# A change to a kernel

A Trainium2 kernel in raw Bass for eight cores. Each change is traced through the code before it is run; then its result is given, and at the end why.

## The inputs

From the reference program:

~~~python
kernel_name = 'mk_recurrent_d1_jaxref_1024_700f85'
~~~

The reference program's inputs, by name, type and shape, before any split over the cores:

~~~text
L0_attn_hidden_states: float32 [16, 2048, 1024]
L0_attn_Wq: float32 [1024, 1024]
L0_attn_Wk: float32 [1024, 1024]
L0_attn_Wv: float32 [1024, 1024]
L0_attn_Wc: float32 [1024, 1024]
L0_attn_terrace_mix: float32 [64]
L0_attn_index_decays: float32 [16, 64]
L0_attn_mega_decays: float32 [16]
L0_ffn_w_gate: int32 [3072, 1024]
L0_ffn_w_up: int32 [3072, 1024]
L0_ffn_w_down: int32 [1024, 3072]
~~~

## The kernel

This version passes the check below. Parts that the changes do not touch are left out, as marked.

~~~python
import numpy as np
import ml_dtypes
import concourse.bass as bass
import concourse.mybir as mybir
from concourse.bass_utils import run_bass_kernel_spmd
F32 = mybir.dt.float32
BF16 = mybir.dt.bfloat16
I32 = mybir.dt.int32
U8 = mybir.dt.uint8
AF = mybir.ActivationFunctionType
ALU = mybir.AluOpType
AXX = mybir.AxisListType.X
bf = ml_dtypes.bfloat16
NB, L, D, H, DH, SEG, R, NCH, FF = 2, 2048, 1024, 16, 64, 64, 32, 16, 3072
EPS_LN = 1e-5
EPS_W = 1e-5
NEG = -1e30
LN2 = 0.6931471805599453
C_TANH = 1.0 / 254.0
C_OUT = 0.5 / 127.0 ** 3
NHC = 24
PERM = [15 - j // 2 if j % 2 == 0 else j // 2 for j in range(16)]
POS = {c: j for j, c in enumerate(PERM)}
UNITS = [(0, 0, "W", 0, 0), (1, 1, "H", 15, 0), (2, 2, "H", 1, 0), (3, 0, "H", 15, 1), (4, 1, "H", 14, 0),
# ... lines 25 to 29 left out
UNIT_AT = {u[0]: u for u in UNITS}
PIECES = [u for u in UNITS if u[2] != "T"]
NPC = len(PIECES)
PIDX = {(k, c, a): x for x, (h, sl, k, c, a) in enumerate(PIECES)}
G_END = (PIDX[("H", 3, 0)] + 1, NPC)
CW = 576
def pcs_table():
    out = []
    for pos in range(16):
        c = PERM[pos]
        for part, k0, k1 in ((0, 0, min(8, c)), (1, 8, c)):
            for g in range(4):
                if k0 + g < k1:
                    out.append((pos, part, g, k0 // 4, (k1 - k0 - g + 3) // 4, k0 + g))
        if c > 0:
            out.append((pos, 2, (c - 1) % 4, (c - 1) // 4, 0, c - 1))
        out.append((pos, 3, c % 4, c // 4, 1, c))
    return out
PCS = pcs_table()
PCS_END = [max(x for x, u in enumerate(PCS) if u[2] == g) for g in range(4)]
E_OFF = {c: 64 * c * (c - 1) for c in range(16)}
E_LEN = 64 * 16 * 15
def piece_span(c, part):
    return (0, min(1024, 128 * c)) if part == 0 else (1024, 128 * c - 1024)
def vw_table():
    out = []
    for m in range(16):
        out.append((1, m, max(16, 2 * m + 1), 7 + m // 2, 9 + m // 2))
    for m in range(8):
        out.append((0, m, 0 if m == 0 else 2 * m + 1, 17 + m // 2, 23 + m // 4))
    return out
VW = vw_table()
NVW = len(VW)
NVB = 8
NWG = 4
SH = 12
HS_PCS = (31, 32, 34, 35)
HS_PCE, HS_W, HS_WE = 4, 5, 6
HS_KVE = (25, 17)
HS_Y = (28, 20)
HS_YE = (29, 21)
class Chain:
    def __init__(self, eng, sem):
        self.eng, self.sem, self.n = eng, sem, 0
        self.at = (sem, 0)
    def did(self, inst, sem=None, count=0):
        if sem is None:
            self.n += 1
            sem, count = self.sem, self.n
        inst.then_inc(sem, 1)
        self.at = (sem, count)
    def ready(self):
        self.after(self.at)
    def after(self, at):
        if at[1] > 0:
            self.eng.wait_ge(*at)
class K:
    def __init__(self):
# ... lines 88 to 90 left out
        self._alloc_psum()
        names = ["bar", "const", "su_a", "su_v", "su_p", "vself", "aself", "pself",
                 "wv", "wvr", "wst", "wc", "cl", "cs0", "cs1", "cs2", "cs3", "cd0", "cd1", "cd2", "cd3",
                 "st", "mv", "rs", "lnx", "lntr", "lncp", "xns",
# ... lines 95 to 101 left out
        self.sem = {n: nc.alloc_semaphore("s_" + n) for n in names}
    def _declare_io(self):
        nc = self.nc
        t = lambda n, s, d, k: nc.dram_tensor(n, s, d, kind=k).ap()
# ... lines 106 to 136 left out
        self.vD = t("vD", [NB, 8, 128, NCH * 128], BF16, i)
        self.yD = t("yD", [NB, 8, 128, L], BF16, i)
        self.gD = t("gD", [NB, L, D], BF16, i)
    def _alloc_sbuf(self):
        nc = self.nc
        A = lambda n, s, d: nc.alloc_sbuf_tensor(n, s, d).ap()
        self.id_sb = A("id_sb", [128, 128], BF16)
        self.half_sb = A("half_sb", [128, 2], F32)
        self.hm_sb = A("hm_sb", [128, SEG], BF16)
        self.hu_sb = A("hu_sb", [128, 128], BF16)
        self.wm0_sb = A("wm0_sb", [128, 192], BF16)
        self.wm_sb = A("wm_sb", [128, 192], BF16)
        self.zero_sb = A("zero_sb", [128, 128], BF16)
        self.tw_col = A("tw_col", [128, 1], F32)
        self.omt = A("omt", [128, SEG], F32)
        self.eid2 = A("eid2", [128, 2 * H], F32)
        self.T4 = A("T4", [128, H * 128], BF16)
        self.Call = A("Call", [128, 3 * CW], BF16)
        self.nm = [A("nm%d" % i, [128, 48], F32) for i in range(2)]
        self.acc = [A("acc%d" % i, [128, 64], F32) for i in range(2)]
        self.nmin = A("nmin", [128, 8], F32)
        self.diff = [A("diff%d" % i, [128, 24], F32) for i in range(2)]
        self.f = [A("f%d" % i, [128, 24], F32) for i in range(2)]
        self.facc = A("facc", [128, 24], F32)
        self.fr = A("fr", [128, 24], F32)
        self.rr = A("rr", [128, 16], F32)
        self.rt = [A("rt%d" % i, [128, 8], F32) for i in range(2)]
        SIZE = 201472
        pool = A("pool", [128, SIZE], U8)
        views = {BF16: pool.bitcast(BF16), F32: pool.bitcast(F32)}
        width = {BF16: 2, F32: 4}
        self.at = 0
        def carve(n, dt):
            o = self.at // width[dt]
            self.at += n * width[dt]
            assert self.at <= SIZE, (self.at, SIZE)
            return views[dt][:, o:o + n]
        self.at = 16 * 1024
        self.tmr_sb = carve(SEG, F32)
        self.idc_sb = carve(H, F32)
        self.idr_sb = carve(H * SEG, F32)
        self.mdr_sb = carve(H, F32)
        self.pw_sb = carve(128, F32)
        self.bd_sb = carve(128, F32)
        self.lnm = carve(H, F32)
        self.mega = carve(H, F32)
        self.eid1 = carve(H, F32)
        self.sh = carve(H, F32)
        self.d0 = carve(512, F32)
        self.d1 = carve(512, F32)
        self.norm = carve(512, F32)
        self.tpow = [carve(128, F32) for _ in range(2)]
        self.tnrm = carve(128, F32)
        assert self.at <= 40 * 1024
        self.at = 0
        self.xf = [carve(D, F32) for _ in range(8)]
        self.tf = [carve(D, F32) for _ in range(2)]
        self.wc_sb = carve(8 * D, BF16)
        self.at = 40 * 1024
        self.wv_sb = carve(8 * D, BF16)
        self.yf = [carve(8 * 512, BF16) for _ in range(2)]
        self.gf = [carve(D, BF16) for _ in range(4)]
        assert self.at <= 84736
        self.at = 84736
        self.wqk_sb = [carve(2 * D, BF16) for _ in range(8)]
        x_at = self.at
        self.xin = [carve(D, F32) for _ in range(6)]
        self.xn = carve(8 * L, BF16)
        self.q_st = [carve(L // 2, BF16) for _ in range(2)]
        self.qt_st = [carve(L // 2, BF16) for _ in range(2)]
        self.k_st = [carve(L // 2, BF16) for _ in range(2)]
        self.kt_st = [carve(L // 2, BF16) for _ in range(2)]
        self.v_st = [carve(D, BF16) for _ in range(3)]
        self.bn = carve(4 * 12, F32)
        self.mv = [carve(8, F32) for _ in range(2)]
        self.rstd = [carve(4, F32) for _ in range(2)]
        self.nmr = [carve(4, F32) for _ in range(2)]
        self.xt = [carve(D, BF16) for _ in range(1)]
        self.at = 80 * 1024
        self.xt.append(carve(D, BF16))
        self.at = 0
        self.qd = [carve(L, BF16) for _ in range(2)]
        self.kd = [carve(L, BF16) for _ in range(2)]
        self.qtd = [carve(L, BF16) for _ in range(2)]
        self.kt = [carve(L, BF16) for _ in range(2)]
        self.v = [carve(L, BF16) for _ in range(2)]
        self.E = carve(E_LEN + 384, BF16)
        self.Ew = carve(16 * 256, BF16)
        self.Ews = [carve(1024, BF16) for _ in range(2)]
        assert self.at <= 85 * 1024
        self.EwT = carve(6 * 768, BF16)
        self.pcs_sb = carve(512, BF16)
        self.w2 = carve(1024, BF16)
        self.vwb = [carve(1024, BF16) for _ in range(NVB)]
        self.kv_sb = [carve(512, BF16) for _ in range(2)]
        self.y_st = [carve(512, BF16) for _ in range(2)]
        assert self.at <= x_at
        self.at = x_at
        self.xb = carve(8 * 512, BF16)
        self.wgu = [carve(2048, BF16) for _ in range(NWG)]
        self.wd = carve(NHC * 512, BF16)
        self.h = carve(NHC * 512, BF16)
        self.th = [carve(512, F32) for _ in range(2)]
        self.t2 = carve(512, F32)
        self.ag = carve(512, F32)
        self.g_st = [carve(512, BF16) for _ in range(2)]
    def _alloc_psum(self):
        nc = self.nc
        P = lambda n, s, d: nc.alloc_psum_tensor(n, s, d).ap()
        self.ps_s = P("ps_s", [128, 2048], F32)
        self.ps_xy = P("ps_xy", [128, 1024], F32)
        self.ps_pm = P("ps_pm", [128, 1024], F32)
        self.ps_x, self.ps_y = self.ps_xy[:, 0:512], self.ps_xy[:, 512:1024]
        self.ps_p, self.ps_m = self.ps_pm[:, 0:512], self.ps_pm[:, 512:1024]
        self.slot = [self.ps_s[:, 0:1024], self.ps_s[:, 1024:2048]]
        self.ps_mb = self.ps_m.bitcast(BF16)
        self.ps_pb = self.ps_p.bitcast(BF16)
        self.ring = (self.slot[0], self.slot[1], self.ps_p)
    def barrier(self, e, k):
        e.drain().then_inc(self.sem["bar"], 1)
        e.wait_ge(self.sem["bar"], 5 * (k + 1))
    def build(self):
        with self.nc.Block() as blk:
            @blk.tensor
            def _(t):
                self.pe_program(t)
            @blk.vector
            def _(v):
                self.dve_program(v)
            @blk.scalar
            def _(s):
                self.act_program(s)
            @blk.gpsimd
            def _(g):
                self.pool_program(g)
            @blk.sync
            def _(sy):
                self.sp_program(sy)
        return self.nc
    def wtile(self, kk):
        return (kk // 2) * 512 + (kk % 2) * 192
    def dup(self, t):
        return t.unsqueeze(2).broadcast_to([128, t.shape[1], 2])
    def pool_program(self, g):
        s = self.sem
        g.memset(self.zero_sb, 0.0).then_inc(s["su_p"], 1)
        g.memset(self.Call, 0.0).then_inc(s["su_p"], 1)
        g.wait_ge(s["x3"], 16)
        for p in range(8):
            if p == 1:
                g.wait_ge(s["x5"], 16)
            if p >= 2:
                g.wait_ge(s["lnx"], 4 + p)
            g.dma_start(out=self.wqk_sb[p], in_=self.wqkT[p]).then_inc(s["wp%d" % p], 16)
        g.wait_ge(s["lnx"], NCH)
        g.dma_start(out=self.wv_sb, in_=self.wvT).then_inc(s["wv"], 16)
        for b in range(NB):
            if b > 0:
                self.pool_out(g, b - 1)
            g.wait_ge(s["lntr"], NCH * (b + 1))
            for par in range(2):
                g.memset(self.Ews[par], 0.0)
            g.memset(self.Ew, 0.0).then_inc(s["su_p"], 1)
            g.wait_ge(s["su_p"], 3 + b)
            self.barrier(g, 2 * b)
            self.pool_main(g, b)
            self.barrier(g, 2 * b + 1)
        self.pool_out(g, NB - 1)
    def pool_out(self, g, b):
        s = self.sem
        for lc in range(NCH):
            it = b * NCH + lc
            g.wait_ge(s["sx"], it + 1)
            g.wait_ge(s["fx%d" % (lc % 8)], 16 * (2 * b + lc // 8 + 1))
            g.tensor_tensor(out=self.xf[lc % 8], in0=self.tf[lc % 2], in1=self.xf[lc % 8],
                            op=ALU.add).then_inc(s["xo"], 1)
    def pool_gu(self, g, u):
        s = self.sem
        if u >= NWG:
            g.wait_ge(s["gu"], 2 * (u - NWG + 1))
            g.wait_ge(s["cs%d" % (u % NWG)], 16 * (u // NWG))
        g.dma_start(out=self.wgu[u % NWG], in_=self.wguT[u]).then_inc(s["lc%d" % (u % NWG)], 16)
    def pool_wd(self, g, dh):
        s = self.sem
        for q in range(4):
            if dh == 1:
                if q < 3:
                    g.wait_ge(s["wf"], q + 1)
                else:
                    g.wait_ge(s["dn"], 4)
                g.wait_ge(s["cd%d" % q], 16)
            g.dma_start(out=self.wd[:, 3072 * q:3072 * q + 3072].rearrange("p (u m) -> p u m", u=6),
                        in_=self.wdT[6 * q:6 * q + 6, :, 512 * dh:512 * dh + 512].rearrange("u p m -> p u m")
                        ).then_inc(s["pd%d" % q], 16)
    def pool_main(self, g, b):
        s = self.sem
        if b == 0:
            for u in range(NWG - 1):
                self.pool_gu(g, u)
            self.pool_wd(g, 0)
        for i in range(17):
            n = b * H + i
            for hs in range(32):
                kind, u, part = self.ffn_part(16 * i + hs // 2 - SH)
                if b == 0 and hs % 2 == 0:
                    if kind == "gu" and part == 1 and u + NWG - 1 < NHC:
                        self.pool_gu(g, u + NWG - 1)
                    if kind == "dn" and u == 3 and part == 1:
                        self.pool_wd(g, 1)
                if i < 16 and hs in (20, 22):
                    self.pool_ews(g, b, n, (hs - 20) // 2)
                if i > 0 and hs in (1, 3):
                    self.pool_ews(g, b, n - 1, 2 + hs // 2)
                if i == 16 and hs == 4:
                    g.wait_ge(s["pcs"], 4 * H * (b + 1))
                    g.dma_start(out=self.wc_sb.rearrange("p (c m) -> p c m", c=8),
                                in_=self.wcT).then_inc(s["wc"], 16)
                self.pool_ffn(g, b, i, hs)
    def ewt_at(self, n, q):
        return 768 * (q + 4 * (n % 2) if q < 2 else q)
    def pool_ews(self, g, b, n, q):
        s = self.sem
        gq = 4 * n + q
        g.wait_ge(s["rt"], 2 * n + q // 2 + 1)
        if gq - 2 >= 4 * b * H:
            g.wait_ge(s["ewt"], gq - 1)
        g.tensor_tensor(
            out=self.Ews[q % 2].rearrange("p (c m) -> p c m", c=4)[:, :, 64:256],
            in0=self.Ew[:, 1024 * q:1024 * q + 1024].rearrange("p (c m) -> p c m", c=4)[:, :, 64:256],
            in1=self.rt[q // 2][:, 4 * (q % 2):4 * (q % 2) + 4].unsqueeze(2).broadcast_to([128, 4, 192]),
            op=ALU.mult).then_inc(s["ews"], 1)
    def pool_ffn(self, g, b, i, hs):
        s = self.sem
        o = self.dn_done(i, hs)
        if o is None:
            return
        blk = o // 8
        O = 32 * b + o
        tc, dh = o % 4, (o % 8) // 4
        t0 = 512 * blk + 128 * tc
        g.wait_ge(s["g"], O + 1)
        g.dma_start(out=self.gD[b, t0:t0 + 128, 512 * dh:512 * dh + 512],
                    in_=self.g_st[o % 2]).then_inc(s["go%d" % (o % 2)], 16)
    def ffn_part(self, p):
        if p < 0 or p >= 256:
            return ("no", 0, 0)
        blk, G, q = p // 64, (p // 16 % 4) * 4 + p % 16 // 4, p % 4
        if G < 12:
            return ("gu", blk * NHC + 2 * G + q // 2, q % 2)
        return ("dn", blk * 8 + 2 * (G - 12) + q // 2, q % 2)
    def dn_done(self, i, hs):
        kind, u, part = self.ffn_part(i * 16 + hs // 2 - 1 - SH)
        return u if hs % 2 == 0 and kind == "dn" and part == 1 else None
    def sp_program(self, sy):
        s = self.sem
        for dst, src in ((self.id_sb, self.c_id), (self.tmr_sb, self.tm_row)):
            sy.dma_start(out=dst, in_=src).then_inc(s["const"], 16)
        for lc in range(6):
            self.sp_x(sy, 0, lc)
        for b in range(NB):
            if b == 0:
                self.sp_late(sy)
                self.sp_xn(sy, 0, 0)
            else:
                self.sp_out(sy, b - 1)
                sy.wait_ge(s["s"], NCH * b)
                sy.dma_start(out=self.wv_sb, in_=self.scr_v).then_inc(s["wvr"], 16)
                for p in range(4, 8):
                    self.sp_wqk(sy, p)
            for p in range(16):
                half, w = p // 8, 16 * b + p
                j = p % 2
                cols = slice(1024 * half, 1024 * half + 1024)
                sy.wait_ge(s["qe"], w + 1)
                sy.dma_start(out=self.qD[b, p % 8][:, cols], in_=self.q_st[j]).then_inc(s["sq%d" % j], 16)
                sy.dma_start(out=self.qtD[b, p % 8][:, cols], in_=self.qt_st[j]).then_inc(s["sq%d" % j], 16)
                sy.wait_ge(s["ke"], w + 1)
                sy.dma_start(out=self.kD[b, p % 8][:, cols], in_=self.k_st[j]).then_inc(s["sq%d" % j], 16)
                if p > 0:
                    self.sp_kt(sy, b, p - 1)
                if p in (1, 5, 9):
                    self.sp_xn(sy, b, (p + 3) // 4)
                if b == 0 and p >= 8:
                    sy.wait_ge(s["wp%d" % (p - 8)], 16)
                    sy.dma_start(out=self.scr_qk[p - 8], in_=self.wqk_sb[p - 8]).then_inc(s["wst"], 16)
            if b == 0:
                sy.wait_ge(s["wv"], 16)
# ... lines 424 to 443 left out
            if b == 0:
                sy.wait_ge(s["wst"], 16 * 9)
            self.barrier(sy, 2 * b)
            self.sp_main(sy, b)
            self.barrier(sy, 2 * b + 1)
        self.sp_out(sy, NB - 1)
        for k in range(8):
            sy.wait_ge(s["fo%d" % k], 32 * NB)
    def sp_late(self, sy):
        s = self.sem
        for dst, src in ((self.half_sb, self.c_half), (self.hm_sb, self.c_hm), (self.hu_sb, self.c_hu),
                         (self.wm0_sb, self.c_wm0), (self.wm_sb, self.c_wm), (self.tw_col, self.tm_col),
                         (self.idc_sb, self.idec_c), (self.idr_sb, self.idec_r),
                         (self.mdr_sb, self.mdec_r), (self.pw_sb, self.c_pw), (self.bd_sb, self.c_bd)):
            sy.dma_start(out=dst, in_=src).then_inc(s["cl"], 16)
    def sp_wqk(self, sy, p):
        sy.dma_start(out=self.wqk_sb[p], in_=self.scr_qk[p]).then_inc(self.sem["wr%d" % p], 16)
    def sp_x(self, sy, b, lc):
        s = self.sem
        sy.dma_start(out=self.xin[lc % 6],
                     in_=self.x[b, lc * 128:lc * 128 + 128, :]).then_inc(s["x%d" % (lc % 6)], 16)
    def x_count(self, b, lc):
        return b * len(range(lc % 6, NCH, 6)) + lc // 6 + 1
    def sp_xf(self, sy, b, u):
        s = self.sem
        lc = self.out_chunk(u)
        if u >= 8:
            sy.wait_ge(s["fo%d" % (u % 8)], 16 * (2 * b + u // 8))
        sy.dma_start(out=self.xf[u % 8], in_=self.x[b, lc * 128:lc * 128 + 128, :]).then_inc(s["fx%d" % (u % 8)], 16)
    def sp_gf(self, sy, b, u):
        s = self.sem
        lc = self.out_chunk(u)
        if u >= 4:
            sy.wait_ge(s["sx"], b * NCH + u - 3)
        if u == 4:
            for j in range(2):
                sy.wait_ge(s["go%d" % j], 16 * 16 * (b + 1))
        sy.dma_start(out=self.gf[u % 4], in_=self.gD[b, lc * 128:lc * 128 + 128, :]).then_inc(s["fg%d" % (u % 4)], 16)
    def out_chunk(self, u):
        return (u + 8) % 16
    def sp_yf(self, sy, b, k):
        s = self.sem
        q = (k + 2) % 4
        if k >= 2:
            sy.wait_ge(s["s"], b * NCH + 4 * (k - 1))
        if k == 2:
            sy.wait_ge(s["yo0"], 32 * (b + 1) * H)
        sy.dma_start(out=self.yf[k % 2].rearrange("p (c m) -> p c m", c=8),
                     in_=self.yD[b].rearrange("c p m -> p c m")[:, :, 512 * q:512 * q + 512]
                     ).then_inc(s["fy%d" % (k % 2)], 16)
# ... lines 494 to 510 left out
    def v_count(self, b, n, j):
        return b * len(range(j, NCH, 3)) + len(range(j, n, 3))
    def sp_xn(self, sy, b, q):
        s = self.sem
        sy.wait_ge(s["lncp"], b * NCH + 4 * q + 4)
        sy.dma_start(out=self.xnD[b, q].rearrange("p (c m) -> p c m", c=8),
                     in_=self.xn.rearrange("p (c m) -> p c m", c=8)[:, :, 512 * q:512 * q + 512]
                     ).then_inc(s["xns"], 16)
    def sp_kt(self, sy, b, p):
        s = self.sem
        sy.wait_ge(s["kte"], 16 * b + p + 1)
        cols = slice(1024 * (p // 8), 1024 * (p // 8) + 1024)
        sy.dma_start(out=self.ktD[b, p % 8][:, cols], in_=self.kt_st[p % 2]).then_inc(s["skt%d" % (p % 2)], 16)
    def sp_main(self, sy, b):
# ... lines 525 to 529 left out
        for i in range(17):
# ... lines 531 to 534 left out
            for c in range(NCH):
# ... lines 536 to 552 left out
                    sy.wait_ge(s["gu"], 2 * 4 * NHC * (b + 1))
                    for lc in range(6):
                        self.sp_x(sy, b + 1, lc)
                if i == 16 and c == 7:
                    sy.wait_ge(s["ewt"], 4 * H * (b + 1))
                    for j in range(2):
                        sy.wait_ge(s["go%d" % j], 16 * (16 * b + 12))
                    for u in range(4):
                        self.sp_gf(sy, b, u)
                if i == 16 and c == 11:
                    sy.wait_ge(s["yo1"], 32 * H * (b + 1))
                    for k in range(2):
                        self.sp_yf(sy, b, k)
    def sp_cast(self, sy, kind, u, part):
        s = self.sem
        if kind == "gu" and part == 1 and u < NHC:
            sy.wait_ge(s["lc%d" % (u % NWG)], 16 * (u // NWG + 1))
            sy.dma_start(out=self.scr_gu[u], in_=self.wgu[u % NWG]).then_inc(s["cs%d" % (u % NWG)], 16)
            if 4 <= u < 8:
                self.sp_wds(sy, u - 4, 0)
        if kind == "dn" and part == 0 and 4 <= u < 8:
            self.sp_wds(sy, u - 4, 1)
    def sp_wds(self, sy, q, dh):
        s = self.sem
        sy.wait_ge(s["pd%d" % q], 16 * (dh + 1))
        sy.dma_start(out=self.scr_wd[dh, :, 6 * q:6 * q + 6, :],
                     in_=self.wd[:, 3072 * q:3072 * q + 3072].rearrange("p (u m) -> p u m", u=6)
                     ).then_inc(s["cd%d" % q], 16)
    def sp_heads(self, sy, b, i):
        s = self.sem
        n = b * H + i
        j = i % 2
        if i >= 2:
            sy.wait_ge(s["S"], NPC * (n - 1))
        p, r0 = i // 2, 64 * (i % 2)
        for half in range(2):
            sy.dma_start(out=self.qd[j][64 * half:64 * half + 64, :],
                         in_=self.qD[b, p, r0:r0 + 64, :]).then_inc(s["ld%d" % j], 16)
            sy.dma_start(out=self.kd[j][64 * half:64 * half + 64, :],
                         in_=self.kD[b, p, r0:r0 + 64, :]).then_inc(s["ld%d" % j], 16)
    def sp_qt(self, sy, b, i):
        s = self.sem
        n = b * H + i
        j = i % 2
        p, r0 = i // 2, 64 * (i % 2)
        if i >= 2:
            sy.wait_ge(s["y"], 2 * (n - 1))
        for half in range(2):
            sy.dma_start(out=self.qtd[j][64 * half:64 * half + 64, :],
                         in_=self.qtD[b, p, r0:r0 + 64, :]).then_inc(s["lt%d" % j], 16)
        if i % 2 == 0:
            if i >= 4:
                sy.wait_ge(s["y"], 2 * (n - 2))
            sy.dma_start(out=self.kt[p % 2], in_=self.ktD[b, p]).then_inc(s["lk%d" % (p % 2)], 16)
            sy.dma_start(out=self.v[p % 2], in_=self.vD[b, p]).then_inc(s["lk%d" % (p % 2)], 16)
    def sp_gu(self, sy, b, u):
        s = self.sem
        U = 4 * NHC * b + u
        if U >= NWG:
            sy.wait_ge(s["gu"], 2 * (U - NWG + 1))
        if NHC <= U < NHC + NWG:
            sy.wait_ge(s["cs%d" % (U % NWG)], 16 * (NHC // NWG))
        sy.dma_start(out=self.wgu[U % NWG], in_=self.scr_gu[u % NHC]).then_inc(s["lw%d" % (U % NWG)], 16)
    def sp_block(self, sy, b, blk, after=None):
        s = self.sem
        if after is not None:
            sy.wait_ge(s["gu"], 2 * (4 * NHC * b + after + 1))
        sy.dma_start(out=self.xb, in_=self.xnD[b, blk]).then_inc(s["xb"], 16)
        if blk == 0 and b > 0:
            self.sp_wd(sy, b, 0, 0)
    def sp_wd(self, sy, b, blk, dh):
        s = self.sem
        B = 4 * b + blk
        for q in range(4):
            if dh == 0:
                if blk > 0 and q == 0:
                    sy.wait_ge(s["dn"], 8 * B)
            elif q < 3:
                sy.wait_ge(s["wf"], 3 * B + q + 1)
            else:
                sy.wait_ge(s["dn"], 8 * B + 4)
            if B == 1 and dh == 0:
                sy.wait_ge(s["cd%d" % q], 32)
            sy.dma_start(out=self.wd[:, 3072 * q:3072 * q + 3072].rearrange("p (u m) -> p u m", u=6),
                         in_=self.scr_wd[dh, :, 6 * q:6 * q + 6, :]).then_inc(s["wd%d" % q], 16)
    def act_program(self, a):
        s = self.sem
        ch = Chain(a, s["aself"])
        self.act_setup(a)
        for b in range(NB):
            if b == 0:
                for lc in range(8):
                    self.act_xt(a, b, lc)
            else:
                for u in range(NCH + 2):
                    if u < NCH and u % 2 == 0:
                        self.act_xt(a, b, u // 2)
                    if u >= 2:
                        self.act_ostore(a, b - 1, u - 2)
            self.act_proj(a, b)
            self.barrier(a, 2 * b)
            self.act_main(a, b)
            self.barrier(a, 2 * b + 1)
        for u in range(NCH):
            self.act_ostore(a, NB - 1, u)
    def act_ostore(self, a, b, u):
        s = self.sem
        lc = self.out_chunk(u)
        a.wait_ge(s["xo"], b * NCH + u + 1)
        a.dma_start(out=self.out[b, lc * 128:lc * 128 + 128, :], in_=self.xf[u % 8]).then_inc(s["fo%d" % (u % 8)], 16)
    def act_xt(self, a, b, lc):
        s = self.sem
        it = b * NCH + lc
        q = lc // 4
        if lc % 4 == 0:
            a.wait_ge(s["mv"], 4 * b + q + 1)
            a.activation(out=self.rstd[q % 2], in_=self.rstd[q % 2], func=AF.Sqrt).then_inc(s["rs"], 1)
        a.wait_ge(s["st"], 4 * b + q + 1)
        if it >= 2:
            a.wait_ge(s["lntr"], it - 1)
        a.activation(out=self.xt[lc % 2], in_=self.xin[lc % 6], func=AF.Identity,
                     scale=self.rstd[q % 2][:, lc % 4:lc % 4 + 1],
                     bias=self.nmr[q % 2][:, lc % 4:lc % 4 + 1]).then_inc(s["lnx"], 1)
        if 1 <= lc < 11:
            a.wait_ge(s["lnx"], it)
            a.dma_start(out=self.xin[(lc + 5) % 6],
                        in_=self.x[b, (lc + 5) * 128:(lc + 5) * 128 + 128, :]).then_inc(s["x%d" % ((lc + 5) % 6)], 16)
    def act_setup(self, a):
        s = self.sem
        a.wait_ge(s["const"], 16 * 2)
        a.activation(out=self.omt, in_=self.tmr_sb, func=AF.Sigmoid, scale=-1.0).then_inc(s["su_a"], 1)
    def act_decays(self, a):
        s = self.sem
        a.wait_ge(s["cl"], 16 * 11)
        a.activation(out=self.tw_col, in_=self.tw_col, func=AF.Sigmoid)
        a.activation(out=self.eid1, in_=self.idc_sb, func=AF.Exp)
        a.activation(out=self.idr_sb, in_=self.idr_sb, func=AF.Exp).then_inc(s["su_a"], 1)
        a.wait_ge(s["su_v"], 1)
        a.activation(out=self.mega, in_=self.lnm, func=AF.Exp).then_inc(s["su_a"], 1)
    def act_tpow(self, a, h):
        s = self.sem
        if h >= 2:
            a.wait_ge(s["su_v"], h)
        a.activation(out=self.tpow[h % 2], in_=self.pw_sb, func=AF.Exp,
                     scale=self.lnm[:, h:h + 1]).then_inc(s["su_a"], 1)
    def act_proj(self, a, b):
        s = self.sem
        for p in range(16):
            j, w = p % 2, 16 * b + p
            if p < 8:
                self.act_xt(a, b, 8 + p)
            a.wait_ge(s["qk"], 48 * b + 2 * p + 2)
            if p >= 2:
                a.wait_ge(s["sq%d" % j], 48 * (w // 2))
            a.activation(out=self.k_st[j], in_=self.unit(b, 2 * p + 1), func=AF.Copy).then_inc(s["ke"], 1)
            if p > 0:
                self.act_kt(a, b, p - 1)
        for lc in range(NCH):
            a.wait_ge(s["qk"], 48 * b + 33 + lc)
            if lc >= 3:
                a.wait_ge(s["sv%d" % (lc % 3)], 16 * self.v_count(b, lc, lc % 3))
            a.activation(out=self.v_st[lc % 3], in_=self.unit(b, 32 + lc), func=AF.Copy).then_inc(s["ve"], 1)
            if lc == 0:
                self.act_kt(a, b, 15)
            if b == 0:
                if lc == 0:
                    self.act_decays(a)
                self.act_tpow(a, lc)
    def act_kt(self, a, b, p):
        s = self.sem
        j, w = p % 2, 16 * b + p
        a.wait_ge(s["kt"], w + 1)
        if p >= 2:
            a.wait_ge(s["skt%d" % j], 16 * (w // 2))
        a.activation(out=self.kt_st[j], in_=self.ps_mb, func=AF.Copy).then_inc(s["kte"], 1)
    def unit(self, b, gi):
        return (self.slot[0], self.slot[1], self.ps_xy)[(gi + (0 if b == 0 else NCH)) % 3]
    def out_unit(self, lc):
        return (self.slot[0], self.slot[1], self.ps_xy)[lc % 3]
    def act_main(self, a, b):
        s = self.sem
        a.wait_ge(s["su_p"], 3 + b)
        for i in range(17):
            n = b * H + i
            for hs in range(32):
                self.act_ffn(a, b, i, hs)
                if i < 16 and hs in (16, 30):
                    self.act_factor(a, n, hs // 30)
                if i > 0:
                    self.act_second(a, n - 1, hs)
                    for jp in range(2):
                        if hs == HS_YE[jp] + 1:
                            self.act_ystore(a, b, n - 1, jp)
                if hs not in UNIT_AT:
                    continue
                h, sl, kind, c, part = UNIT_AT[hs]
                if kind == "T":
                    if c < 2 and i < 16:
                        self.act_ewt(a, n, c)
                    if c >= 2 and i > 0:
                        self.act_ewt(a, n - 1, c)
                elif i < 16:
                    if kind == "W":
                        self.act_window(a, n, c, sl)
                    else:
                        self.act_piece(a, n, c, part, sl)
    def act_window(self, a, n, q, sl):
        s = self.sem
        hp = n % 2
        a.wait_ge(s["mx"], NPC * n + PIDX[("W", q, 0)] + 1)
        if n > 0:
            a.wait_ge(s["pcs"], 4 * (n - 1) + q + 1)
            a.wait_ge(s["ews"], 4 * (n - 1) + q + 1)
        for kk in range(4):
            j = 4 * q + kk
            o = self.wtile(kk)
            inst = a.activation(out=self.Ew[:, 256 * j + 64:256 * j + 256], in_=self.ring[sl][:, o:o + 192],
                                func=AF.Exp, bias=self.nm[hp][:, 32 + j:33 + j],
                                accum_out=self.acc[hp][:, 32 + j:33 + j])
        inst.then_inc(s["ex"], 1)
    def act_piece(self, a, n, c, part, sl):
        s = self.sem
        hp, j = n % 2, 16 * part + POS[c]
        m0, w = piece_span(c, part)
        e0 = E_OFF[c] + m0
        a.wait_ge(s["mx"], NPC * n + PIDX[("H", c, part)] + 1)
        a.activation(out=self.E[:, e0:e0 + w], in_=self.ring[sl][:, 0:w], func=AF.Exp,
                     bias=self.nm[hp][:, j:j + 1], accum_out=self.acc[hp][:, j:j + 1]).then_inc(s["ex"], 1)
    def act_factor(self, a, n, g):
        s = self.sem
        a.wait_ge(s["df"], 2 * n + g + 1)
        if n > 0:
            a.wait_ge(s["C"], 2 * (n - 1) + g + 1)
        a.activation(out=self.f[g], in_=self.diff[g], func=AF.Exp).then_inc(s["fx"], 1)
    def act_ewt(self, a, n, q):
        s = self.sem
        a.wait_ge(s["ewt"], 4 * n + q + 1)
        k = 2 * (n - 1) if q < 2 else 2 * n
        if k > 0:
            a.wait_ge(s["y"], k)
        o = self.ewt_at(n, q)
        a.activation(out=self.EwT[:, o:o + 768], in_=self.ps_pb[:, 0:768],
                     func=AF.Copy).then_inc(s["ewe"], 1)
    def act_second(self, a, m, hs):
        s = self.sem
        if hs == HS_PCE:
            a.wait_ge(s["pcs"], 4 * m + 4)
            if m > 0:
                a.wait_ge(s["w"], m)
            a.activation(out=self.pcs_sb, in_=self.ps_m, func=AF.Copy).then_inc(s["pce"], 1)
        if hs == HS_WE:
            a.wait_ge(s["w"], m + 1)
            if m > 0:
                a.wait_ge(s["vw"], NVW * m)
            a.activation(out=self.w2.rearrange("p (k t) -> p k t", t=2), in_=self.dup(self.ps_m),
                         func=AF.Copy).then_inc(s["we"], 1)
        for jp, end in ((1, 16), (0, 24)):
            if hs == HS_KVE[jp]:
                k = 2 * m + (1 if jp == 1 else 2)
                a.wait_ge(s["kv"], NVW * m + end)
                if m > 0:
                    a.wait_ge(s["y"], k - 2)
                a.activation(out=self.kv_sb[jp], in_=self.ps_m, func=AF.Copy).then_inc(s["kve"], 1)
        for jp in range(2):
            if hs == HS_YE[jp]:
                k = 2 * m + (1 if jp == 1 else 2)
                a.wait_ge(s["y"], k)
                if m > 0:
                    a.wait_ge(s["yo%d" % jp], 32 * m)
                a.activation(out=self.y_st[jp], in_=self.ps_m, func=AF.Copy).then_inc(s["ye"], 1)
    def act_ystore(self, a, b, m, jp):
        s = self.sem
        hh = m % H
        a.wait_ge(s["ye"], 2 * m + (1 if jp == 1 else 2))
        for half in range(2):
            t0 = 1024 * jp + 512 * half
            a.dma_start(out=self.yD[b, hh // 2, 64 * (hh % 2):64 * (hh % 2) + 64, t0:t0 + 512],
                        in_=self.y_st[jp][64 * half:64 * half + 64, :]).then_inc(s["yo%d" % jp], 16)
    def act_ffn(self, a, b, i, hs):
        s = self.sem
        if hs % 2 == 0:
            kind, u, part = self.ffn_part(16 * i + hs // 2 - SH)
            if kind == "gu" and part == 1:
                U = 4 * NHC * b + u
                a.wait_ge(s["gu"], 2 * U + 1)
                if U >= 2:
                    a.wait_ge(s["a"], 2 * (U - 2) + 1)
                a.activation(out=self.th[U % 2], in_=self.ps_x, func=AF.Tanh, scale=C_TANH).then_inc(s["th"], 1)
        o = self.dn_done(i, hs)
        if o is not None:
            O = 32 * b + o
            a.wait_ge(s["dn"], O + 1)
            if O > 0:
                a.wait_ge(s["g"], O)
            a.activation(out=self.t2, in_=(self.ps_x if o % 2 == 0 else self.ps_y), func=AF.Tanh,
                         scale=0.5 * C_OUT).then_inc(s["t2"], 1)
    def dve_program(self, v):
        ch = Chain(v, self.sem["vself"])
        for b in range(NB):
            if b == 0:
                for lc in range(4):
                    self.dve_stats(v, ch, b, lc)
                self.dve_rstd(v, ch, b, 0)
                for lc in range(4, 8):
                    self.dve_stats(v, ch, b, lc)
                    self.dve_xn(v, ch, b, lc - 4)
                self.dve_rstd(v, ch, b, 1)
                for lc in range(4, 8):
                    self.dve_xn(v, ch, b, lc)
                for lc in range(8, 12):
                    self.dve_stats(v, ch, b, lc)
                self.dve_rstd(v, ch, b, 2)
            else:
                for lc in range(2):
                    self.dve_stats(v, ch, b, lc)
                nst = 2
                for lc in range(NCH):
                    self.dve_out(v, ch, b - 1, lc)
                    if lc >= 3 and lc % 2 == 1:
                        self.dve_xn(v, ch, b, lc // 2 - 1)
                    if nst < 12 and lc in (0, 1, 2, 4, 6, 8, 9, 10, 12, 15):
                        self.dve_stats(v, ch, b, nst)
                        if nst % 4 == 3:
                            self.dve_rstd(v, ch, b, nst // 4)
                        nst += 1
                self.dve_xn(v, ch, b, 7)
            self.dve_proj(v, ch, b)
            self.barrier(v, 2 * b)
            self.dve_main(v, ch, b)
            self.barrier(v, 2 * b + 1)
        for lc in range(NCH):
            self.dve_out(v, ch, NB - 1, lc)
    def dve_decays(self, v, ch):
        s = self.sem
        def op(inst):
            ch.did(inst)
            ch.ready()
        v.wait_ge(s["cl"], 16 * 11)
        op(v.tensor_scalar(out=self.lnm, in0=self.mdr_sb, scalar1=float(SEG), scalar2=LN2, op0=ALU.mult, op1=ALU.min))
        ch.did(v.tensor_scalar_max(out=self.lnm, in0=self.lnm, scalar1=-3000.0), s["su_v"], 1)
        for par in range(2):
            op(v.memset(self.nm[par], -NEG))
            op(v.memset(self.acc[par], 0.0))
        v.wait_ge(s["su_a"], 3)
        op(v.reduce_sum(out=self.sh, in_=self.idr_sb.rearrange("p (h l) -> p h l", h=H), axis=AXX))
        op(v.tensor_tensor(out=self.eid2.rearrange("p (h t) -> p h t", t=2),
                           in0=self.eid1.unsqueeze(2).broadcast_to([128, H, 2]),
                           in1=self.half_sb.unsqueeze(1).broadcast_to([128, H, 2]), op=ALU.mult))
        d0 = self.d0.rearrange("p (h r) -> p h r", h=H)
        d1 = self.d1.rearrange("p (h r) -> p h r", h=H)
        op(v.tensor_copy(out=d0, in_=self.mega.unsqueeze(2).broadcast_to([128, H, 32])))
        op(v.tensor_copy(out=d1, in_=self.sh.unsqueeze(2).broadcast_to([128, H, 32])))
        op(v.memset(d0[:, :, 0:1], 0.0))
        op(v.memset(d1[:, :, 0:1], 0.0))
        op(v.tensor_tensor_scan(out=self.norm, data0=self.d0, data1=self.d1, initial=0.0, op0=ALU.mult, op1=ALU.add))
        op(v.tensor_scalar_add(out=self.norm, in0=self.norm, scalar1=EPS_W))
        op(v.reciprocal(out=self.norm, in_=self.norm))
    def dve_T4(self, v, ch, h):
        s = self.sem
        v.wait_ge(s["su_a"], 4 + h)
        ch.did(v.tensor_tensor(out=self.tnrm.rearrange("p (j r) -> p j r", j=4),
                               in0=self.bd_sb.rearrange("p (j r) -> p j r", j=4),
                               in1=self.norm[:, 32 * h:32 * h + 32].unsqueeze(1).broadcast_to([128, 4, 32]),
                               op=ALU.mult))
        ch.ready()
        ch.did(v.tensor_tensor(out=self.T4[:, 128 * h:128 * h + 128], in0=self.tpow[h % 2], in1=self.tnrm,
                               op=ALU.mult), s["su_v"], 2 + h)
        ch.ready()
    def dve_stats(self, v, ch, b, lc):
        s = self.sem
        k, q = lc % 4, lc // 4
        mv = self.mv[q % 2]
        v.wait_ge(s["x%d" % (lc % 6)], 16 * self.x_count(b, lc))
        bn = self.bn[:, 12 * k:12 * k + 12]
        ch.ready()
        ch.did(v.bn_stats(out=bn[:, 0:6], in_=self.xin[lc % 6][:, 0:512]))
        ch.did(v.bn_stats(out=bn[:, 6:12], in_=self.xin[lc % 6][:, 512:1024]))
        ch.ready()
        ch.did(v.bn_aggr(out=mv[:, 2 * k:2 * k + 2], in_=bn))
    def dve_rstd(self, v, ch, b, q):
        s = self.sem
        mvv = self.mv[q % 2].rearrange("p (k t) -> p k t", t=2)
        if 4 * b + q >= 2:
            v.wait_ge(s["lnx"], 16 * b + 4 * q - 4)
        ch.ready()
        ch.did(v.tensor_scalar_add(out=self.rstd[q % 2].unsqueeze(2), in0=mvv[:, :, 1:2], scalar1=EPS_LN),
               s["mv"], 4 * b + q + 1)
        v.wait_ge(s["rs"], 4 * b + q + 1)
        ch.did(v.reciprocal(out=self.rstd[q % 2], in_=self.rstd[q % 2]))
        ch.ready()
        ch.did(v.scalar_tensor_tensor(out=self.nmr[q % 2].unsqueeze(2), in0=mvv[:, :, 0:1], scalar=-1.0,
                                      in1=self.rstd[q % 2].unsqueeze(2), op0=ALU.mult, op1=ALU.mult),
               s["st"], 4 * b + q + 1)
    def ln_bank(self, lc):
        return self.ps_mb if lc < 8 and lc % 2 == 1 else self.ps_pb
    def dve_xn(self, v, ch, b, lc):
        s = self.sem
        it = b * NCH + lc
        xnv = self.xn.rearrange("p (c m) -> p c m", c=8)
        v.wait_ge(s["lntr"], it + 1)
        if b > 0 and lc == 0:
            v.wait_ge(s["xns"], 64 * b)
        ch.did(v.tensor_copy(out=xnv[:, :, lc * 128:lc * 128 + 128],
                             in_=self.ln_bank(lc).rearrange("p (c m) -> p c m", c=8)), s["lncp"], it + 1)
    def dve_proj(self, v, ch, b):
        s = self.sem
        for p in range(16):
            j, w = p % 2, 16 * b + p
            if p < 4:
                self.dve_stats(v, ch, b, 12 + p)
            v.wait_ge(s["qk"], 48 * b + 2 * p + 1)
            if p >= 2:
                v.wait_ge(s["sq%d" % j], 48 * (w // 2))
            ps = self.unit(b, 2 * p)
            if p == 0 and b == 0:
                v.wait_ge(s["su_a"], 1)
            ch.did(v.tensor_scalar_mul(out=self.q_st[j], in0=ps, scalar1=0.125))
            ch.did(v.tensor_tensor(out=self.qt_st[j].rearrange("p (r l) -> p r l", l=SEG),
                                   in0=ps.rearrange("p (r l) -> p r l", l=SEG),
                                   in1=self.omt.unsqueeze(1).broadcast_to([128, 16, SEG]), op=ALU.mult),
                   s["qe"], w + 1)
            if p == 3:
                self.dve_rstd(v, ch, b, 3)
            if p < 8:
                self.dve_xn(v, ch, b, 8 + p)
        if b == 0:
            self.dve_decays(v, ch)
            for h in range(H):
                self.dve_T4(v, ch, h)
    def dve_main(self, v, ch, b):
        s = self.sem
        v.wait_ge(s["su_p"], 3 + b)
        for i in range(17):
            n = b * H + i
            m = n - 1
            for hs in range(32):
                self.dve_ffn(v, ch, b, i, hs)
                if i < 16:
                    if hs in (15, 29):
                        self.dve_nmin(v, ch, n, hs // 29)
                    if hs in (18, 31):
                        self.dve_facc(v, ch, n, hs // 31)
                    if hs == 19:
                        self.dve_rr(v, ch, n, 0)
                    if hs == 20:
                        self.dve_fr(v, ch, n, 0)
                if i > 0:
                    if hs == 0:
                        self.dve_rr(v, ch, m, 1)
                    if hs == 1:
                        self.dve_C(v, ch, m, 1)
                if i < 16 and hs in UNIT_AT:
                    h, sl, kind, c, part = UNIT_AT[hs]
                    if kind == "W":
                        self.dve_window(v, ch, n, c, sl)
                    if kind == "H":
                        self.dve_piece(v, ch, n, c, part, sl)
                if i < 16:
                    if hs in (15, 29):
                        self.dve_diff(v, ch, n, hs // 29)
                    if hs in (18, 31):
                        self.dve_Z(v, ch, n, hs // 31)
                    if hs == 19:
                        self.dve_rt(v, ch, n, 0)
                    if hs == 20:
                        self.dve_C(v, ch, n, 0)
                if i > 0:
                    if hs == 0:
                        self.dve_fr(v, ch, m, 1)
                        self.dve_rt(v, ch, m, 1)
                    self.dve_vw(v, ch, m, hs)
    def dve_window(self, v, ch, n, q, sl):
        s = self.sem
        x = PIDX[("W", q, 0)]
        v.wait_ge(s["S"], NPC * n + x + 1)
        ps = self.ring[sl].rearrange("p (k m) -> p k m", k=2)[:, :, 0:384].rearrange("p k (j m) -> p k j m", j=2)
        ch.did(v.tensor_reduce(out=self.nm[n % 2][:, 32 + 4 * q:36 + 4 * q].rearrange("p (k j) -> p k j", k=2),
                               in_=ps, axis=AXX, op=ALU.max, negate=True), s["mx"], NPC * n + x + 1)
        self.at_max = ch.at
    def dve_piece(self, v, ch, n, c, part, sl):
        s = self.sem
        x = PIDX[("H", c, part)]
        j = 16 * part + POS[c]
        m0, w = piece_span(c, part)
        v.wait_ge(s["S"], NPC * n + x + 1)
        ch.did(v.tensor_reduce(out=self.nm[n % 2][:, j:j + 1], in_=self.ring[sl][:, 0:w], axis=AXX, op=ALU.max,
                               negate=True), s["mx"], NPC * n + x + 1)
        self.at_max = ch.at
    def group(self, t, g, k):
        return t.rearrange("p (t j) -> p t j", j=16)[:, 0:k, 8 * g:8 * g + 8]
    def dve_nmin(self, v, ch, n, g):
        ch.after(self.at_max)
        ch.did(v.tensor_reduce(out=self.nmin, in_=self.group(self.nm[n % 2], g, 3).rearrange("p t j -> p j t"),
                               axis=AXX, op=ALU.min))
        self.at_nmin = ch.at
    def dve_diff(self, v, ch, n, g):
        s = self.sem
        ch.after(self.at_nmin)
        if n > 0:
            v.wait_ge(s["fx"], 2 * (n - 1) + g + 1)
        ch.did(v.tensor_tensor(out=self.diff[g].rearrange("p (t j) -> p t j", t=3),
                               in0=self.nmin.unsqueeze(1).broadcast_to([128, 3, 8]),
                               in1=self.group(self.nm[n % 2], g, 3), op=ALU.subtract), s["df"], 2 * n + g + 1)
    def dve_facc(self, v, ch, n, g):
        s = self.sem
        v.wait_ge(s["fx"], 2 * n + g + 1)
        v.wait_ge(s["ex"], NPC * n + G_END[g])
        ch.did(v.tensor_tensor(out=self.facc.rearrange("p (t j) -> p t j", t=3),
                               in0=self.f[g].rearrange("p (t j) -> p t j", t=3),
                               in1=self.group(self.acc[n % 2], g, 3), op=ALU.mult))
        self.at_facc = ch.at
    def dve_Z(self, v, ch, n, g):
        ch.after(self.at_facc)
        ch.did(v.reduce_sum(out=self.acc[n % 2][:, 48 + 8 * g:56 + 8 * g],
                            in_=self.facc.rearrange("p (t j) -> p j t", t=3), axis=AXX))
        self.at_Z = ch.at
    def dve_rr(self, v, ch, n, g):
        ch.after(self.at_Z)
        ch.did(v.reciprocal(out=self.rr.rearrange("p (t j) -> p t j", t=2),
                            in_=self.acc[n % 2].rearrange("p (t j) -> p t j", t=4)[:, 2:4, 8 * g:8 * g + 8]))
        self.at_rr = ch.at
    def dve_rt(self, v, ch, n, g):
        s = self.sem
        ch.after(self.at_rr)
        if n > 0:
            v.wait_ge(s["ews"], 4 * (n - 1) + 2 * g + 2)
        ch.did(v.tensor_scalar_mul(out=self.rt[g], in0=self.rr[:, 0:8], scalar1=self.tw_col), s["rt"], 2 * n + g + 1)
    def dve_fr(self, v, ch, n, g):
        ch.after(self.at_rr)
        ch.did(v.tensor_tensor(out=self.fr.rearrange("p (t j) -> p t j", t=3),
                               in0=self.f[g].rearrange("p (t j) -> p t j", t=3),
                               in1=self.rr[:, 8:16].unsqueeze(1).broadcast_to([128, 3, 8]), op=ALU.mult))
        self.at_fr = ch.at
# ... lines 1086 to 1123 left out
    def dve_ffn(self, v, ch, b, i, hs):
        s = self.sem
        p = i * 16 + hs // 2 - SH
        if hs % 2 == 1:
            kind, u, part = self.ffn_part(p)
            if kind == "gu" and part == 1:
                U = 4 * NHC * b + u
# ... lines 1131 to 1134 left out
        if hs % 2 == 0:
            kind, u, part = self.ffn_part(p - 1)
            if kind == "gu" and part == 1:
                U = 4 * NHC * b + u
# ... lines 1139 to 1145 left out
        if o is not None:
            O = 32 * b + o
            v.wait_ge(s["t2"], O + 1)
            if o >= 2 or b > 0:
                v.wait_ge(s["go%d" % (o % 2)], 16 * (O // 2))
            ch.did(v.scalar_tensor_tensor(out=self.g_st[o % 2], in0=self.t2, scalar=1.0,
                                          in1=(self.ps_x if o % 2 == 0 else self.ps_y), op0=ALU.add, op1=ALU.mult),
                   s["g"], O + 1)
    def dve_out(self, v, ch, b, lc):
        s = self.sem
        it = b * NCH + lc
        v.wait_ge(s["s"], it + 1)
        v.wait_ge(s["fg%d" % (lc % 4)], 16 * (4 * b + lc // 4 + 1))
        if lc >= 2:
            v.wait_ge(s["xo"], it - 1)
        ch.did(v.scalar_tensor_tensor(out=self.tf[lc % 2], in0=self.out_unit(lc), scalar=0.5 * C_OUT,
                                      in1=self.gf[lc % 4], op0=ALU.mult, op1=ALU.mult), s["sx"], it + 1)
    def pe_program(self, t):
        s = self.sem
        t.wait_ge(s["const"], 16 * 2)
        for b in range(NB):
# ... lines 1167 to 1176 left out
            self.pe_proj(t, b)
            self.barrier(t, 2 * b)
            self.pe_main(t, b)
            self.barrier(t, 2 * b + 1)
        t.wait_ge(s["wc"], 16 * NB)
        for lc in range(NCH):
            self.pe_out(t, NB - 1, lc)
    def pe_ln(self, t, b, lc):
        s = self.sem
        it = b * NCH + lc
        t.wait_ge(s["lnx"], it + 1)
        k = it if lc >= 8 else it - 1
        if lc >= 2 and k > 0:
            t.wait_ge(s["lncp"], k)
        for dc in range(8):
            mm = t.matmul(self.ln_bank(lc)[:, dc * 128:dc * 128 + 128], self.xt[lc % 2][:, dc * 128:dc * 128 + 128],
                          self.id_sb, start=True, stop=True, is_transpose=True)
        mm.then_inc(s["lntr"], 1)
# ... lines 1195 to 1209 left out
    def unit_freed(self, t, b, gi):
        s = self.sem
        if gi < 0:
            if b > 0:
                t.wait_ge(s["sx"], b * NCH + gi + 1)
        elif gi >= 32:
            t.wait_ge(s["ve"], b * NCH + gi - 31)
        elif gi % 2 == 0:
            t.wait_ge(s["qe"], 16 * b + gi // 2 + 1)
        else:
            t.wait_ge(s["ke"], 16 * b + gi // 2 + 1)
# ... lines 1221 to 1257 left out
    def pe_kt(self, t, b, p):
        s = self.sem
        w = 16 * b + p
        t.wait_ge(s["ke"], w + 1)
        if p > 0:
            t.wait_ge(s["kte"], w)
        for c in range(8):
            mm = t.matmul(self.ps_mb[:, c * 128:c * 128 + 128],
                          self.k_st[p % 2][:, 128 * c:128 * c + 128], self.id_sb,
                          start=True, stop=True, is_transpose=True)
        mm.then_inc(s["kt"], 1)
# ... lines 1269 to 1301 left out
        before = [u for u in UNITS[:x] if u[1] == sl]
# ... lines 1303 to 1455 left out
    def pe_ffn(self, t, b, i, hs):
# ... lines 1457 to 1461 left out
        if kind == "gu":
            U = 4 * NHC * b + u
# ... lines 1464 to 1483 left out
        O = 32 * b + u
# ... lines 1485 to 1523 left out
def _tiles(w):
    n_out, n_in = w.shape
    return np.ascontiguousarray(w.reshape(n_out, n_in // 128, 128).transpose(2, 1, 0))
# ... lines 1527 to 1550 left out
~~~

## The check

Each version is built for the chip and then run in the instruction-level simulator with its race detector on. The run must end, and the outputs must be finite and agree with the reference within bounds. A version can fail by a data race, a semaphore race, a deadlock, NaN or inf, wrong values, a read of memory that it has not written, or a refusal by the build. The simulator fills memory that was never written with NaN and refuses most reads of bytes that still belong to an earlier tile. The race detector takes semaphore waits and drains, with what follows from them, as order. Queue order serves between TensorE's matmuls and transposes, except in the row-tile case below; on another engine it does not order a compute instruction's write after an earlier compute instruction's read, whatever the distance. It also counts as data races, when nothing orders them, two engines on one PSUM bank and 32-partition quadrant, reads included; two matmuls from different row tiles of one tiling mode into one bank and quadrant; and two Pool instructions in which different Q7 cores both read or both write the same 16 partitions, the cores being counted from each operand's start partition. A wait on an engine's compute instruction covers its earlier compute instructions. Most reads of SBUF or PSUM bytes last written under another tensor's name are refused, padding included.

## Change 1, to the kernel above

~~~diff
--- before.py
+++ after.py
@@ -254,7 +254,7 @@
         self.ring = (self.slot[0], self.slot[1], self.ps_p)
     def barrier(self, e, k):
         e.drain().then_inc(self.sem["bar"], 1)
-        e.wait_ge(self.sem["bar"], 5 * (k + 1))
+        e.wait_ge(self.sem["bar"], 9 * (k // 2) + (5 if k % 2 == 0 else 9))
     def build(self):
         with self.nc.Block() as blk:
             @blk.tensor
@@ -300,7 +300,6 @@
             g.wait_ge(s["su_p"], 3 + b)
             self.barrier(g, 2 * b)
             self.pool_main(g, b)
-            self.barrier(g, 2 * b + 1)
         self.pool_out(g, NB - 1)
     def pool_out(self, g, b):
         s = self.sem
@@ -670,6 +669,9 @@
         a.wait_ge(s["st"], 4 * b + q + 1)
         if it >= 2:
             a.wait_ge(s["lntr"], it - 1)
+        if b > 0 and lc == 0:
+            for j in range(2):
+                a.wait_ge(s["go%d" % j], 16 * 16 * b)
         a.activation(out=self.xt[lc % 2], in_=self.xin[lc % 6], func=AF.Identity,
                      scale=self.rstd[q % 2][:, lc % 4:lc % 4 + 1],
                      bias=self.nmr[q % 2][:, lc % 4:lc % 4 + 1]).then_inc(s["lnx"], 1)
@@ -870,12 +872,13 @@
                     self.dve_out(v, ch, b - 1, lc)
                     if lc >= 3 and lc % 2 == 1:
                         self.dve_xn(v, ch, b, lc // 2 - 1)
+                    if lc == 15:
+                        self.dve_xn(v, ch, b, 7)
                     if nst < 12 and lc in (0, 1, 2, 4, 6, 8, 9, 10, 12, 15):
                         self.dve_stats(v, ch, b, nst)
                         if nst % 4 == 3:
                             self.dve_rstd(v, ch, b, nst // 4)
                         nst += 1
-                self.dve_xn(v, ch, b, 7)
             self.dve_proj(v, ch, b)
             self.barrier(v, 2 * b)
             self.dve_main(v, ch, b)
~~~

### Trace

1. The hunks in order:
 - `barrier`: the `bar` target becomes `9*(k//2) + 5` for even k and `9*(k//2) + 9` for odd k.
 - `pool_program`: `self.barrier(g, 2 * b + 1)` is removed, a drain, an increment and a wait on `bar`.
 - `act_xt`: for b > 0, lc 0, two waits `go0`/`go1` >= 256·b precede the write of `xt[0]`.
 - `dve_program`, b = 1: `dve_xn(7)` moves inside lc 15, ahead of `dve_stats(11)` and `dve_rstd(2)`.

2. Counts on `bar`. Barrier 0: five drains, target 5. Barrier 1: four engines, 9. Barrier 2: five, 14. Barrier 3: four, 18. All match.

3. Can Pool's barrier-2 increment stand in for one of barrier 1's? Before it, `pool_out(g, 0)` waits `sx` >= 1..16. `sx` comes from `dve_out`, which DVE issues after its own wait `bar` >= 9. By then all four increments are in, so Pool's is the tenth at the earliest. Likewise no engine reaches barrier 1 before Pool's increment at barrier 0. The target sets are unambiguous.

4. What did Pool's removed drain cover? Pool's batch-0 accesses after barrier 0 are the writes of `Ews`, reads of `Ew` and `rt`, DMAs into `wgu`, `wd` and `wc_sb`, and DMAs out of `g_st`. Byte ranges in `pool`: `Ew` 72448-80640, `Ews` 80640-84736, `g_st` 199424-201472. Later tenants: `yf` 57344-73728, `gf` 73728-81920, `xt[1]` 81920-83968, `xt[0]` 197696-199744.

5. `xt[0]` shares 199424-199744 with `g_st[0]`. Is the last store (o = 30) finished before ACT writes there? Each parity gets 16 stores a batch, 16 each: 256. ACT waits `go0` >= 256·1 before the activation. A parity's stores are serialised by `go%d >= 16 * (O // 2)` in `dve_ffn`, so 256 means that all landed. Those waits sit after the `Sqrt`, but it touches only `rstd` (197632-197664), outside `g_st`. Can this hang? The last `pool_ffn` is at i 16, hs 24, and needs `g` 32 from `dve_main`, ahead of barrier 1. Pool needs nothing after barrier 1 to issue it.

6. `xt[1]` and `gf` over `Ews`/`Ew`. The last `pool_ews` is n 15, q 3, at i 16, hs 3. ACT runs `act_ewt(15, 2..3)` at i 16 with `wait_ge(s["ewt"], 4 * n + q + 1)`, reaching 64; SP waits `ewt` >= 64 before `sp_gf`. `pe_ewt` is left out; `ewt` reports the PE transpose that consumes `Ews`, and act_window's `ews` waits match that numbering. The chain Pool write, PE read, `ewt`, ACT write does not use Pool's drain.

7. Pool against itself: `memset(self.Ew)` in batch 1 follows Pool's own reads of `Ew`, and queue order does not order a write after a read. The drain did. Now: the reads raise `ews`, PE consumes, PE passes barrier 1, DVE raises `sx`, Pool waits it. Also `lntr` >= 32 precedes the memsets, so PE has finished reading `xt[1]`. The Trainium skill's GPSIMD page says that consecutive Pool instructions are no barrier between cores; here a semaphore path intervenes.

8. `pool_out(0)` straight after `pool_main`: it reads `tf` after `sx`, reads and writes `xf` after `fx`. Pool's earlier operands do not overlap 0-40960. `wc_sb` starts at 40960 and PE waits `wc`. The `wgu`/`wd` loads are waited through `lc`/`pd` by SP (`sp_cast`, `sp_wds`), which joins barrier 1. `rt` is guarded by `ews` in `dve_rt`. `gD` reads wait `go`, in `sp_main` for the first four and in `sp_gf` from u 4 on.

9. The DVE move. At lc 15 the order is now `dve_out(15)`, `dve_xn(6)`, `dve_xn(7)`, `dve_stats(11)`, `dve_rstd(2)`. `lncp` stays monotone: 23, 24. `dve_xn(7)` waits `lntr` 24, hence `lnx` 24: ACT's `act_xt(7)` at u 14, after `act_ostore(11)` needing `xo` 12, already supplied. It uses q 1's statistics, so nothing later on DVE is needed. `pe_ln(7)` waits `lncp` 22, met. `dve_rstd(2)` waits `rs` from `act_xt(8)`, after `xo` 16, which follows `dve_out(15)`. PE's order in lines 1167-1176 is left out, but `pe_ln(8)` needs `lncp` 24, so transpose 7 cannot depend on it.

10. Chain state: `dve_stats(11)` now awaits `lncp` 24 through `ch.ready()`, and `dve_stats(12)` awaits `st` 7; both are the latest DVE instruction, covering earlier ones. `bn` and `mv` reuse stays ordered.

11. Batch 1's end: barrier 3 at 18 without Pool. Afterwards nothing rewrites `g_st`; `sp_gf` u 4 waits `go` 512.

12. Weighed up, no fault is found. The riskiest access is ACT's write of `xt[0]` over `g_st[0]`, closed by the new `go` wait. The forecast is that the version passes, the left-out PE lines being the residual doubt.

Verdict before the run: it passes the check (chance of passing: 88 in 100).

### Result

The version passed the check. It also gave the right result on a Trainium2 chip.

## Why change 1 passed

A near version failed with a data race:

~~~text
RaceCondition: Single-core race (core 0)
WRITE(pool) without proper synchronization with prior op READ(pool) that updates s_go0 to 256, but this WRITE only waited on s_go0 >= 240. The prior op is SDMA packets on SWDGE queue 0 (qPoolDynamic) engines 0,1,2,3,4,5,6,7,8,9,10,11,12,13,14,15 (#72 on engine 0).
Prior Instruction I-33044 :  PL DMACopy out=[dt.bfloat16@gD_set+1835520:[[1024, 128], [1, 512]]] in=[dt.bfloat16@pool_set+99712:[[100736, 128], [1, 512]]] queue=qPoolDynamic mode=Copy oob_is_err=True cce_op=AluOpType.bypass single_packet=False ant_dge_precooked=False  update:S[s_go0]+=16
[cut]
~~~

From that version to this one:

~~~diff
--- before.py
+++ after.py
@@ -670,4 +670,7 @@
         if it >= 2:
             a.wait_ge(s["lntr"], it - 1)
+        if b > 0 and lc == 0:
+            for j in range(2):
+                a.wait_ge(s["go%d" % j], 16 * 16 * b)
         a.activation(out=self.xt[lc % 2], in_=self.xin[lc % 6], func=AF.Identity,
                      scale=self.rstd[q % 2][:, lc % 4:lc % 4 + 1],
~~~

`xt[0]` occupies bytes 197696 to 199744 of `pool`, and `g_st[0]` starts at 199424, so 320 bytes per partition are shared. In batch 0 Pool stores `g_st[0]` to `gD` by DMA. In batch 1 ACT's first `act_xt` writes `xt[0]`. With Pool's `self.barrier(g, 2 * b + 1)` gone, the new wait on `go0` orders the two: 16 stores of 16 make 256, and `16 * 16 * b` at b = 1 is 256.

The near version lacks exactly those three lines. Its message names the DMA read at element 99712, byte 199424, with target `gD` offset 1835520 = 1792 * 1024 + 512. That is token 1792, column half 1, so o = 30, the last even store, which raises `s_go0` to 256. The write had only the 240 implied by `v.wait_ge(s["go%d" % (o % 2)], 16 * (O // 2))` for o = 30. The message cuts off before naming the writer, but the repair points to it: the three lines stand on ACT right before the write of `xt[0]`, the only other view carved over these bytes.

The rule comes from the message: the overwrite must be ordered after the store's completion, here by a wait for the count that it brings. In the earlier kernel Pool's drain and the barrier likely gave that order. `go1` guards `g_st[1]` at 200448, which `xt[0]` does not reach.

The trace in hindsight. The forecast was right. Step 5 decided it: it found the overlap of `xt[0]` with `g_st[0]`, counted 16 stores per parity to 256, and closed it with the new `go` wait. The near version's message confirms the store and the count of 256; the 240 that the write did wait for is not in the trace.

Steps 6, 8, 9 and 11 leaned on left-out lines: `pe_ewt`, `sp_main`, `pe_program` and `sp_out`. The pass settles for this run the doubts of steps 6 and 9: the `ewt` path orders `Ews` without Pool's drain, and the moved `dve_xn(7)` does not deadlock. It also bears out the `bar` counts of steps 2 and 3.

To carry over. When Pool is taken out of a barrier, list the DMAs it issued before that point, and check that each later write over their source bytes, under whatever view of the pool, is ordered after them, for instance by a wait for the last DMA's full semaphore count.
